# A change to a kernel

A Trainium2 kernel in raw Bass. Each change is traced through the code before it is run; then its result is given, and at the end why.

## The inputs

From the reference program:

~~~python
kernel_name = 'mk_flamingo_gated_d1_seqx_r4_1e1a6c'
~~~

The reference program's inputs, by name, type and shape:

~~~text
x: float32 [8, 256, 512]
ctx_2048: float32 [8, 256, 512]
g_xattn: float32 [1]
g_ffn: float32 [1]
L0_xattn_theta_w: float32 [128, 256]
L0_xattn_theta_b: float32 [128]
L0_xattn_phi_w: float32 [128, 256]
L0_xattn_phi_b: float32 [128]
L0_xattn_g_w: float32 [128, 256]
L0_xattn_g_b: float32 [128]
L0_xattn_ln_gamma: float32 [128, 512]
L0_xattn_ln_beta: float32 [128, 512]
L0_xattn_out_w: float32 [256, 128]
L0_xattn_out_b: float32 [256]
L0_ffn_w1: float32 [2048, 512]
L0_ffn_w2: float32 [2048, 512]
L0_ffn_w3: float32 [512, 2048]
~~~

## The kernel

This version passes the check below. Parts that the changes do not touch are left out, as marked.

~~~python
from contextlib import ExitStack
import concourse.bass as bass
from concourse import mybir
F32 = mybir.dt.float32
BF16 = mybir.dt.bfloat16
F32R = mybir.dt.float32r
ALU = mybir.AluOpType
ACT = mybir.ActivationFunctionType
AX_X = mybir.AxisListType.X
P = 128
ROUND = 1.5 * 2.0 ** 23
LN_EPS = 1e-5
RMS_EPS = 1e-6
QUANT_EPS = 1e-5
QMAX = 127.0
class Tally:
    def __init__(self, sem):
        self.sem, self.n = sem, 0
    def inc(self, ins):
        ins.then_inc(self.sem, 1)
        self.n += 1
    def wait(self, eng):
        eng.wait_ge(self.sem, self.n)
def gated_cross_attention_bitffn(nc, x, ctx_in, pack_a, pack_b, pack_c, w1t, w2t, w3t, out):
    B, D, T = x.shape
    L = pack_b.shape[1] // 4
    FF = w1t.shape[1]
    DH = D // P
    TC = T // P
    NT = B * DH
    NU = NT // 2
    KI = T // P
    KF = FF // P
    FC = FF // 512
    WCOLS = KI * FF
    WCH = WCOLS // 4
    WP = WCOLS // 8
    HF = FF // 2
# ... lines 39 to 44 left out
    with ExitStack() as ctx:
        def sb(name, shape, dt=F32):
            return ctx.enter_context(nc.sbuf_tensor(name, shape, dt))
        def ps(name, shape, dt=F32):
            return ctx.enter_context(nc.psum_tensor(name, shape, dt))
        def sem(name):
            return ctx.enter_context(nc.semaphore(name))
# ... lines 52 to 54 left out
        c_sb = sb("c_sb", [P, 2, DH, T])
        xn = sb("xn", [P, DH, T])
        th = sb("th", [P, 2, T], F32R)
# ... lines 58 to 61 left out
        probT = sb("probT", [P, TC, T])
# ... lines 63 to 66 left out
        theta_w = pa[:, 0:D].rearrange("p (h l) -> p h l", h=DH)
        biases = pa[:, D:D + 3 + DH]
        gates = pa[:, D + 3 + DH:D + 5 + DH]
        phi_w = pb[:, 0:D].rearrange("p (h l) -> p h l", h=DH)
        g_w = pb[:, D:2 * D].rearrange("p (h l) -> p h l", h=DH)
        gam, bet, out_w = pc[:, 0:T], pc[:, T:2 * T], pc[:, 2 * T:2 * T + D]
        tg = sb("tg", [P, 2])
# ... lines 74 to 76 left out
        neghalf = sb("neghalf", [P, 2])
        xst = sb("xst", [P, DH, 6])
        xmv = sb("xmv", [P, DH, 2])
        xve = sb("xve", [P, DH])
        xrs = sb("xrs", [P, DH])
        nmax = sb("nmax", [P, TC])
        esum = sb("esum", [P, TC])
# ... lines 84 to 106 left out
        h_sb = [stage[:, S1 + (4 + 2 * k) * WP:S1 + (6 + 2 * k) * WP] for k in range(2)]
        hq = [prob[:, k, 0:2].rearrange("p a t -> p (a t)").bitcast(BF16) for k in range(2)]
        hT = [prob[:, k, 2:4].rearrange("p a t -> p (a t)").bitcast(BF16) for k in range(2)]
        def turned_h(t):
            if t >= NT - 2:
                return (gs, probT)[t - (NT - 2)][:, 0:2].rearrange("p a t -> p (a t)").bitcast(BF16)
            return hT[t % 2]
        xo = [stage[:, 4 * WP + k * T:4 * WP + (k + 1) * T] for k in range(2)]
        def result(t):
            return c_sb[:, 1, t - (NT - 2)] if t >= NT - 2 else xo[t % 2]
        junk = xn[:, :, :].rearrange("p h t -> p (h t)")
        banks = [ps(f"bank{n}", [P, 512]) for n in range(8)]
        b_th, b_ph, b_g, b_tx, b_st = banks[0], banks[1], banks[2], banks[3], banks[7]
        b_pt = [banks[4], banks[5]]
        def b_turn(i, c):
            return banks[2] if (i, c) == (B - 1, 2) else banks[4] if i == B - 1 and c == 3 else b_pt[c % 2]
        turned_blocks = [probT, wq[:, 2 * WCOLS:2 * WCOLS + 2 * TC * T].bitcast(F32).rearrange("p (q t) -> p q t", q=TC)]
        def by_blocks(i):
            return 1 <= i <= B - 3
        def by_rows(i, part):
            return part.rearrange("l (c m) -> l m c", c=TC) if by_blocks(i) else part
        def turn_no(i, c):
            return c if i == 0 else TC * (i - (B - 3)) + c
        def turned_p(i, c):
            if by_blocks(i):
                return turned_blocks[i % 2][:, :, c * P:(c + 1) * P]
            return c_sb[:, 0, 0] if (i, c) == (B - 1, 2) else probT[:, 0] if i == B - 1 and c == 3 else probT[:, c % 2]
        def b_sc(i, c):
            return banks[(4, 5, 6, 2)[c] if i == 0 else (0, 1, 4 if 2 <= i < B - 1 else 0, 2)[c]]
        def b_total(k):
            return banks[6] if k == 0 else b_st
        def b_out(i, o):
            if i < B - 2:
                return (banks[5], banks[6])[o]
            return ((banks[2], banks[6]), (banks[6], banks[2]))[i - (B - 2)][o]
        b_dn = [banks[3], banks[7]]
        b_last = [banks[7], banks[0]]
        def b_down(t):
            return banks[6] if t == NT - 2 else b_dn[t % 2]
        pair0, pair1, pair2 = (banks[0], banks[1]), (banks[2], banks[6]), (banks[4], banks[5])
        def up_banks(n):
            if n < 8:
                return (pair0, pair2, pair0, pair2, pair0, pair1, pair2, pair0)[n]
            return (pair2, pair0, pair1)[(n - 8) % 3]
        (pa_loaded, pb_loaded, gw_loaded, pc_loaded, xa_loaded, ca_loaded, ident_made, gates_ready, xvar_ready, xrstd_ready, xn_ready, cb_made,
         xc_made, proj_done, th_ready, ph_ready, g_ready, thl_ready, phl_ready, sc_done, smax_ready, exp_done, rsum_ready,
         pnorm_ready, pT_done, pT_ready, tx_done, lmean_ready, mu_done, dev_ready, var_done, txvar_ready, txrstd_ready,
         gam_done, hn_ready, z_ready, out_done, x2_ready, wabs_done, wpart_ready, wtot_done, winv_ready, wround_done,
         wq_done) = [sem(n) for n in (
            "pa_loaded", "pb_loaded", "gw_loaded", "pc_loaded", "xa_loaded", "ca_loaded", "ident_made", "gates_ready", "xvar_ready",
            "xrstd_ready", "xn_ready", "cb_made", "xc_made", "proj_done", "th_ready", "ph_ready", "g_ready", "thl_ready",
            "phl_ready", "sc_done", "smax_ready", "exp_done", "rsum_ready", "pnorm_ready", "pT_done", "pT_ready", "tx_done",
            "lmean_ready", "mu_done", "dev_ready", "var_done", "txvar_ready", "txrstd_ready", "gam_done", "hn_ready",
            "z_ready", "out_done", "x2_ready", "wabs_done", "wpart_ready", "wtot_done", "winv_ready", "wround_done",
            "wq_done")]
        x_loaded = [sem(f"x_loaded{b}") for b in range(B)]
# ... lines 163 to 177 left out
        def piece(k, p):
            at = (k % 2) * WCOLS + p * WP
            return stage[:, at:at + WP]
        @block.sync
        def _(sp):
            def load_x(b):
                sp.dma_start(x2[:, 2 * b * T:2 * (b + 1) * T].rearrange("p (h t) -> p h t", h=DH), x_v[b])\
                    .then_inc(x_loaded[b], 16)
            def load_c(b):
                if b >= 2:
                    sp.wait_ge(xc_made, 2 * (b - 1))
                sp.dma_start(c_sb[:, b % 2], c_v[b]).then_inc(c_loaded[b % 2], 16)
            def load_weight(k, c):
                n = w_views[k].shape[1] // 4
                if k == 2:
                    sp.wait_ge(wq_done, 2 * c + 2)
                dst = stage[:, (k % 2) * WCOLS + c * WCH:(k % 2) * WCOLS + (c + 1) * WCH]
                sp.dma_start(dst.rearrange("p (k f) -> p k f", k=n), w_views[k][:, n * c:n * (c + 1), :])\
                    .then_inc(w_loaded[k % 2][c], 16)
# ... lines 197 to 204 left out
            sp.dma_start(x2[:, 0:T], x_v[0][:, 0]).then_inc(xa_loaded, 16)
            sp.dma_start(c_sb[:, 0, 0], c_v[0][:, 0]).then_inc(ca_loaded, 16)
            sp.dma_start(x2[:, T:2 * T], x_v[0][:, 1]).then_inc(x_loaded[0], 16)
            sp.dma_start(c_sb[:, 0, 1], c_v[0][:, 1]).then_inc(c_loaded[0], 16)
            sp.dma_start(pb[:, 0:D], pack_b[:, 0:D]).then_inc(pb_loaded, 16)
            sp.dma_start(pb[:, D:2 * D], pack_b[:, D:2 * D]).then_inc(gw_loaded, 16)
# ... lines 211 to 242 left out
            def turn_x(u):
                sp.wait_ge(xq_ready, u + 1)
                if u >= 2:
                    sp.wait_ge(up2_done, 8 * (u - 1))
                sp.dma_start_transpose(xT[u % 2].rearrange("p (n r) -> p n r", r=P), xq).then_inc(xT_loaded[u % 2], 16)
# ... lines 248 to 258 left out
            def store(t):
                sp.wait_ge(xo_ready, t + 1)
                sp.dma_start(out_v[:, t:t + 1, :], result(t).rearrange("p (k t) -> p k t", k=1))\
                    .then_inc(xo_free[t % 2], 16)
# ... lines 263 to 279 left out
        def _(pool):
            G = nc.gpsimd
# ... lines 282 to 289 left out
            def power(dst, src):
                return G.tensor_tensor(dst, src, neghalf[:, 0:src.shape[1]], ALU.pow)
            def x_root(i):
                pool.wait_ge(xvar_ready, 2 * i + 2)
                pool.wait_ge(xn_ready, 2 * i)
                link.inc(G.tensor_scalar(xve[:, :], xmv[:, :, 1], LN_EPS, 1.0, ALU.add, ALU.mult))
                link.wait(pool)
                power(xrs[:, :], xve[:, :]).then_inc(xrstd_ready, 1)
            def x_norm(b):
                pool.wait_ge(xrstd_ready, b + 2)
                pool.wait_ge(proj_done, 3 * b)
                for o in range(DH):
                    G.tensor_scalar(xn[:, o], x2[:, (2 * b + o) * T:(2 * b + o + 1) * T], xmv[:, o, 0:1], xrs[:, o:o + 1],
                                    ALU.subtract, ALU.mult).then_inc(xn_ready, 1)
            def x_root_first():
                for o in range(DH):
                    pool.wait_ge(xvar_ready, o + 1)
                    link.inc(G.tensor_scalar(xve[:, o:o + 1], xmv[:, o, 1:2], LN_EPS, 1.0, ALU.add, ALU.mult))
                    link.wait(pool)
                    power(xrs[:, o:o + 1], xve[:, o:o + 1]).then_inc(xrstd_ready, 1)
            def tx_root(i):
                pool.wait_ge(txvar_ready, i + 1)
                power(tsc[:, 5:6], tsc[:, 4:5]).then_inc(txrstd_ready, 1)
            def normalise(i, chunks=TC):
                pool.wait_ge(rsum_ready, i + 1)
                for c in range(chunks):
                    G.tensor_scalar(prob[:, i % 2, c], prob[:, i % 2, c], rsum[:, c:c + 1], 1.0, ALU.mult, ALU.mult)\
                        .then_inc(pnorm_ready, 1)
            def gated_context(i):
                if i < 2:
                    pool.wait_ge(gates_ready, 1)
                if i == 0:
                    pool.wait_ge(xn_ready, DH)
                pool.wait_ge(proj_done, 3 * i + 1)
                for o in range(DH):
                    at = c_sb[:, i % 2, o]
                    G.tensor_scalar(at, at, biases[:, 3 + o:4 + o], tg[:, 0:1], ALU.add, ALU.mult).then_inc(cb_made, 1)
            def weight_round(k, p):
                if p == 0:
                    pool.wait_ge(winv_ready, k + 1)
                G.tensor_scalar(piece(k, p), piece(k, p), winv[:, 0:1], ROUND, ALU.mult, ALU.add).then_inc(wround_done, 1)
            def rounds(k, lo, hi):
                for p in range(lo, hi):
                    weight_round(k, p)
            def prep_root(u):
                fmv, fsc = fmv_u[:, u % 2], fsc_u[:, u % 2]
                pool.wait_ge(fvar_ready, 2 * u + 2)
                link.inc(G.tensor_scalar(fsc[:, 0], fmv[:, :, 1], LN_EPS, 1.0, ALU.add, ALU.mult))
                link.wait(pool)
                link.inc(power(fsc[:, 1], fsc[:, 0]))
                link.wait(pool)
                link.inc(G.tensor_tensor(fsc[:, 4], fmv[:, :, 1], fsc[:, 1], ALU.mult))
                link.wait(pool)
                link.inc(G.tensor_tensor(fsc[:, 5], fsc[:, 4], fsc[:, 1], ALU.mult))
                link.wait(pool)
                link.inc(G.tensor_scalar(fsc[:, 2], fsc[:, 5], RMS_EPS, 1.0, ALU.add, ALU.mult))
                link.wait(pool)
                link.inc(power(fsc[:, 3], fsc[:, 2]))
                link.wait(pool)
                G.tensor_tensor(fsc[:, 7], fsc[:, 1], fsc[:, 3], ALU.mult).then_inc(fr_ready, 1)
            def prep_quant(u):
                y, fsc = y_sb[u % 2], fsc_u[:, u % 2]
                pool.wait_ge(fqs_ready, 2 * u + 2)
                for k in range(2):
                    link.inc(G.tensor_scalar(y[:, k], y[:, k], fsc[:, 11, k:k + 1], ROUND, ALU.mult, ALU.add))
                if u >= 1:
                    pool.wait_ge(xT_loaded[(u - 1) % 2], 16 * ((u - 1) // 2 + 1))
                link.wait(pool)
                G.tensor_scalar(xq, y[:, :, :].rearrange("p k t -> p (k t)"), -ROUND, 1.0, ALU.add, ALU.mult)\
                    .then_inc(xq_ready, 1)
# ... lines 360 to 394 left out
            x_root_first()
            gated_context(0)
            x_root(1)
            for i in range(1, B):
                normalise(i - 1, TC - 1 if i == 1 else TC)
                gated_context(i)
                if i + 1 < B:
                    x_root(i + 1)
                if i == 6:
                    prep_root(0)
                elif i == 7:
                    prep_quant(0)
                if 3 <= i <= 5:
                    rounds((i - 2) // 2, 4 * (i % 2), 4 * (i % 2) + 2)
                if i + 1 < B:
                    x_norm(i + 1)
                if i >= 2:
                    tx_root(i - 2)
                if i == 2:
                    rounds(0, 0, 4)
                elif 3 <= i <= 5:
                    rounds((i - 2) // 2, 4 * (i % 2) + 2, 4 * (i % 2) + 4)
                elif i == 7:
                    prep_root(1)
                    rounds(2, 0, 2)
            normalise(B - 1, 2)
            rounds(2, 2, 3)
            tx_root(B - 2)
            rounds(2, 3, 4)
            prep_quant(1)
            rounds(2, 4, 6)
            tx_root(B - 1)
            rounds(2, 6, 8)
            root_h(0)
            quant_h(0)
            prep_root(2)
            for t in range(2, NT):
                u = t // 2 + 1
                root_h(t - 1)
                quant_h(t - 1)
                if t % 2 == 0 and u < NU:
                    prep_quant(u)
                if t % 2 == 1 and u + 1 < NU:
                    prep_root(u + 1)
            root_last()
        @block.scalar
        def _(act):
            A = nc.scalar
# ... lines 443 to 445 left out
            def weight_abs(k, p):
                if p % 2 == 0 or (k, p) == (0, 3):
                    act.wait_ge(w_loaded[k % 2][p // 2], 16 * (k // 2 + 1))
                at = k * WCOLS + (4 + p % 4 if k == 2 else p) * WP
                if k == 2 and p >= 4:
                    act.wait_ge(wabs_done, 13 + p - 3)
                A.activation(wq[:, at:at + WP], piece(k, p), ACT.Abs, accum_out=wsum[:, k, p:p + 1]).then_inc(wabs_done, 1)
            def weight_sign(k, p):
                act.wait_ge(wround_done, 8 * k + p + 1)
                at = k * WCOLS + p * WP
                A.activation(wq[:, at:at + WP], piece(k, p), ACT.Sign, bias=neground[:, 0:1]).then_inc(wq_done, 1)
            M, S = weight_abs, weight_sign
            weight_work = {
                0: (None,) * 7,
                1: (None, None, None, (M, 0, 3), None, (M, 0, 4), (M, 0, 5)),
                2: ((M, 0, 6), (M, 0, 7), None, (M, 1, 0), (M, 1, 1), (M, 1, 2), (M, 1, 3)),
                3: ((M, 1, 4), (M, 1, 5), (M, 1, 6), (M, 1, 7), None, (S, 0, 0), (S, 0, 1)),
                4: ((S, 0, 2), (S, 0, 3), (S, 0, 4), (S, 0, 5), None, (S, 0, 6), (S, 0, 7)),
                5: ((S, 1, 0), (S, 1, 1), (S, 1, 2), (S, 1, 3), (M, 2, 0), (M, 2, 1), (M, 2, 2)),
                6: ((S, 1, 4), (M, 2, 3), (M, 2, 4), (M, 2, 5), None, (M, 2, 6), (M, 2, 7)),
                7: ((S, 1, 5), (S, 1, 6), (S, 1, 7), None, None, None, None),
            }
            def slot(i, n):
                if weight_work[i][n] is not None:
                    step, k, p = weight_work[i][n]
                    step(k, p)
            def theta_high(i):
                act.wait_ge(proj_done, 3 * i + 1)
                A.activation(by_rows(i, th[:, 0]), b_th[:, :], ACT.Identity, bias=biases[:, 0:1]).then_inc(th_ready, 1)
            def phi_high(i):
                act.wait_ge(proj_done, 3 * i + 2)
                A.activation(ph[:, 0], b_ph[:, :], ACT.Identity, bias=biases[:, 1:2]).then_inc(ph_ready, 1)
            def g_copy(i):
                act.wait_ge(proj_done, 3 * i + 3)
                A.copy(gs[:, i % 2], b_g[:, :]).then_inc(g_ready, 1)
            def relu(i):
                act.wait_ge(hn_ready, i + 1)
                A.activation(hn[:, :], hn[:, :], ACT.Relu).then_inc(z_ready, 1)
            def p_copy(i, c):
                act.wait_ge(pT_done, turn_no(i, c) + 1)
                A.copy(turned_p(i, c), b_turn(i, c)[:, :]).then_inc(pT_ready, 1)
            def exp(i, c):
                act.wait_ge(smax_ready, 4 * i + c + 1)
                A.activation(prob[:, i % 2, c], b_sc(i, c)[:, :], ACT.Exp, bias=nmax[:, c:c + 1],
                             accum_out=esum[:, c:c + 1]).then_inc(exp_done, 1)
            def normalise(i):
                act.wait_ge(rsum_ready, i + 1)
                for c in range(2 if i else 3, TC):
                    at = prob[:, i % 2, c]
                    A.activation(at, at, ACT.Copy, scale=rsum[:, c:c + 1]).then_inc(pnorm_ready, 1)
            def center(u):
                act.wait_ge(fvar_ready, 2 * u + 2)
                if u >= 2:
                    act.wait_ge(xq_ready, u - 1)
                for k in range(2):
                    A.activation(y_sb[u % 2][:, k], x2[:, (2 * u + k) * T:(2 * u + k + 1) * T], ACT.Identity, scale=-1.0,
                                 bias=fmv_u[:, u % 2, k, 0:1]).then_inc(y_ready, 1)
            def silu(t, c):
                n, u, k = 4 * t + c, t // 2, t % 2
                if c == 0 and k == 0:
                    act.wait_ge(s12_ready, 4 * u + 4)
                if n >= 3:
                    act.wait_ge(hm_done, n - 2)
                act.wait_ge(up1_done, n + 1)
                A.activation(sil[n % 3], up_banks(n)[0][:, :], ACT.Silu, scale=s12[:, u % 2, 0, k:k + 1]).then_inc(sil_done, 1)
            def square(t, half):
                act.wait_ge(hm_done, 4 * t + 2 * half + 2)
                if half == 0 and t >= 1:
                    act.wait_ge(hms_ready, t)
                if (t, half) == (1, 1):
# ... lines 516 to 518 left out
            def square_last(part):
                act.wait_ge(hm_done, 4 * (NT - 1) + 3 + part)
                lo = HF + part * 512
                A.activation(junk[:, lo - HF:lo - HF + 512], h_sb[1][:, lo:lo + 512], ACT.Square,
                             accum_out=ssq[:, 1 + part:2 + part]).then_inc(sq_done, 1)
# ... lines 524 to 609 left out
            act.wait_ge(hT_loaded[1][0], 16 * (NU - 1))
            A.activation(hq[1][:, 0:HF], h_sb[1][:, 0:HF], ACT.Identity, bias=neground[:, 0:1]).then_inc(tail_q_ready, 1)
            act.wait_ge(xo_ready, NT + 1)
            act.dma_start(out_v[:, NT - 1, T // 2:T], result(NT - 1)[:, T // 2:T]).then_inc(last_stored, 16)
        @block.vector
        def _(dve):
            V = nc.vector
            link = Tally(dve_chain)
            def x_tile(t):
                return x2[:, t * T:(t + 1) * T]
            def x_stats(b, o):
                if b == 0:
                    dve.wait_ge((xa_loaded, x_loaded[0])[o], 16)
                    link.inc(V.bn_stats(xst[:, o], x_tile(o)))
                    link.wait(dve)
                    V.bn_aggr(xmv[:, o], xst[:, o]).then_inc(xvar_ready, 1)
                    return
                if o == 0:
                    dve.wait_ge(x_loaded[b], 16)
                link.inc(V.bn_stats(xst[:, o], x_tile(2 * b + o)))
                if o == DH - 1:
                    link.wait(dve)
                    dve.wait_ge(xn_ready, 2 * b)
                    for k in range(DH):
                        V.bn_aggr(xmv[:, k], xst[:, k]).then_inc(xvar_ready, 1)
            def x_norm(b):
                dve.wait_ge(xvar_ready, 2 * b + 2)
                if b >= 1:
                    dve.wait_ge(xrstd_ready, b + 2)
                    dve.wait_ge(proj_done, 3 * b)
                for o in range(DH):
                    if b == 0:
                        dve.wait_ge(xrstd_ready, o + 1)
                    V.tensor_scalar(xn[:, o], x_tile(2 * b + o), xmv[:, o, 0:1], xrs[:, o:o + 1], ALU.subtract, ALU.mult)\
                        .then_inc(xn_ready, 1)
            def residual(b):
                for o in range(DH):
                    if b >= 2:
                        dve.wait_ge(xn_ready, 2 * b + 2)
                    dve.wait_ge(cb_made, 2 * b + o + 1)
                    V.tensor_tensor(x_tile(2 * b + o), c_sb[:, b % 2, o], x_tile(2 * b + o), ALU.add).then_inc(xc_made, 1)
            def low_part(i, dst, bank, column, high_ready, low_ready):
                dve.wait_ge(high_ready, i + 1)
                high, low = (by_rows(i, dst[:, part]) if dst is th else dst[:, part] for part in range(2))
                V.scalar_tensor_tensor(low, bank[:, :], biases[:, column:column + 1], high, ALU.add, ALU.subtract)\
                    .then_inc(low_ready, 1)
            def row_max(i, c):
                dve.wait_ge(sc_done, 4 * i + c + 1)
                V.tensor_reduce(nmax[:, c:c + 1], b_sc(i, c)[:, :], AX_X, ALU.max, negate=True).then_inc(smax_ready, 1)
            def sum_inverse(i):
                dve.wait_ge(exp_done, 4 * i + 4)
                if i >= 1:
                    dve.wait_ge(pnorm_ready, 4 * i)
                V.reciprocal(rsum[:, :], esum[:, :]).then_inc(rsum_ready, 1)
            def turn_blocks(i, c):
                dve.wait_ge(pnorm_ready, 4 * i + c + 1)
                if c == 0 and i >= 2:
                    dve.wait_ge(blocks_moved, 256 * (i - 1))
                V.transpose(blocks[:, :].rearrange("p (s k r c) -> p c k s r", s=4, k=TC, c=TC)[:, c],
                            prob[:, i % 2, c].rearrange("p (k s r) -> p k s r", s=4, r=32)).then_inc(blocks_ready, 1)
            def tx_mean(i):
                dve.wait_ge(tx_done, i + 1)
                link.inc(V.bn_stats(tst[:, :], b_tx[:, :]))
                link.wait(dve)
                link.inc(V.bn_aggr(tmv[:, :], tst[:, :]))
                link.wait(dve)
                V.tensor_scalar(tsc[:, 0:1], tmv[:, 0:1], biases[:, 2:3], None, ALU.add).then_inc(lmean_ready, 1)
            def tx_dev(i):
                dve.wait_ge(mu_done, i + 1)
                dve.wait_ge(lmean_ready, i + 1)
                link.inc(V.tensor_scalar(tsc[:, 2:3], b_st[:, 0:1], tsc[:, 0:1], None, ALU.subtract))
                link.inc(V.tensor_scalar(tsc[:, 1:2], b_st[:, 0:1], -1.0, biases[:, 2:3], ALU.mult, ALU.add))
                dve.wait_ge(dve_chain, link.n - 1)
                V.tensor_scalar(tsc[:, 3:4], tsc[:, 2:3], tsc[:, 2:3], tmv[:, 1:2], ALU.mult, ALU.add).then_inc(dev_ready, 1)
            def tx_var(i):
                dve.wait_ge(var_done, i + 1)
                V.tensor_scalar(tsc[:, 4:5], b_st[:, 1:2], LN_EPS, None, ALU.add).then_inc(txvar_ready, 1)
            def tx_gamma(i):
                if i >= 1:
                    dve.wait_ge(out_done, 2 * i)
                link.wait(dve)
                V.scalar_tensor_tensor(hn[:, :], b_tx[:, :], tsc[:, 1:2], gam[:, :], ALU.add, ALU.mult).then_inc(gam_done, 1)
            def tx_norm(i):
                dve.wait_ge(txrstd_ready, i + 1)
                dve.wait_ge(gam_done, i + 1)
                V.scalar_tensor_tensor(hn[:, :], hn[:, :], tsc[:, 5:6], bet[:, :], ALU.mult, ALU.add).then_inc(hn_ready, 1)
            def add_out(i, o):
                dve.wait_ge(out_done, 2 * i + o + 1)
                dve.wait_ge(xc_made, 2 * i + o + 1)
                V.scalar_tensor_tensor(x_tile(2 * i + o), b_out(i, o)[:, :], tg[:, 0:1], x_tile(2 * i + o), ALU.mult, ALU.add)\
                    .then_inc(x2_ready, 1)
            def weight_abs(p):
                dve.wait_ge(w_loaded[0][p // 2], 16)
                link.inc(V.tensor_reduce(wsum[:, 0, p:p + 1], piece(0, p), AX_X, ALU.add, apply_absolute_value=True))
            def weight_part(k):
                dve.wait_ge(wabs_done, 8 * k + 5)
                link.wait(dve)
                V.tensor_reduce(wpart[:, :], wsum[:, k], AX_X, ALU.add).then_inc(wpart_ready, 1)
            def weight_scale(k):
                dve.wait_ge(wtot_done, k + 1)
                link.inc(V.tensor_scalar(wmt[:, :], b_total(k)[:, 4:5], 1.0 / WCOLS, QUANT_EPS, ALU.mult, ALU.max))
                link.wait(dve)
                if k >= 1:
                    dve.wait_ge(wround_done, 8 * k)
                V.reciprocal(winv[:, :], wmt[:, :]).then_inc(winv_ready, 1)
                link.inc(V.tensor_scalar(fk[:, k:k + 1], wmt[:, :], 1.0 / QMAX, tg[:, 1:2] if k == 2 else -1.0, ALU.mult, ALU.mult))
            def row_stats(u, k):
                dve.wait_ge(x2_ready, 2 * u + k + 1)
                link.inc(V.bn_stats(fst_u[:, u % 2, k], x_tile(2 * u + k)))
            def prep_mean(u):
                link.wait(dve)
                for k in range(2):
                    V.bn_aggr(fmv_u[:, u % 2, k], fst_u[:, u % 2, k]).then_inc(fvar_ready, 1)
            def prep_max(u, k):
                dve.wait_ge(y_ready, 2 * u + 1 + k)
                link.inc(V.tensor_reduce(fsc_u[:, u % 2, 6, k:k + 1], y_sb[u % 2][:, k], AX_X, ALU.max,
                                         apply_absolute_value=True))
            def prep_scale(u):
# ... lines 728 to 739 left out
                for w in range(2):
                    for k in range(2):
                        V.tensor_scalar(s12[:, u % 2, w, k:k + 1], fsc[:, 9, k:k + 1], fk[:, w:w + 1], None, ALU.mult)\
                            .then_inc(s12_ready, 1)
            def hmul(t, c):
                n, u, k = 4 * t + c, t // 2, t % 2
                dve.wait_ge(up2_done, n + 1)
                dve.wait_ge(sil_done, n + 1)
                if c == 0 and k == 0:
                    dve.wait_ge(s12_ready, 4 * u + 4)
                if c == 0 and t >= 2:
                    dve.wait_ge(hq_ready, 2 * (t - 1))
                V.scalar_tensor_tensor(h_sb[k][:, c * 512:(c + 1) * 512], up_banks(n)[1][:, :], s12[:, u % 2, 1, k:k + 1],
                                       sil[n % 3], ALU.mult, ALU.mult).then_inc(hm_done, 1)
            def absmax(t, half):
                dve.wait_ge(hm_done, 4 * t + 2 * half + 2)
                link.inc(V.tensor_reduce(m2[:, half:half + 1], h_sb[t % 2][:, half * HF:(half + 1) * HF], AX_X, ALU.max,
                                         apply_absolute_value=True))
            def absmax_last(part):
# ... lines 759 to 763 left out
                if part == 0:
                    link.inc(V.tensor_scalar(hsc[:, 8:9], m2[:, 0:1], m2[:, 1:2], None, ALU.max))
                else:
                    link.inc(V.tensor_scalar(hsc[:, 0:1], m2[:, 2:3], hsc[:, 8:9], None, ALU.max))
            def hidden_max(t):
                link.wait(dve)
                link.inc(V.tensor_scalar(hsc[:, 0:1], m2[:, 0:1], m2[:, 1:2], None, ALU.max))
            def hidden_scale(t):
                dve.wait_ge(hr_ready, t + 1)
# ... lines 773 to 775 left out
                link.inc(V.reciprocal(hsc[:, 6:7], hsc[:, 4:5]))
                link.inc(V.tensor_scalar(dq[:, t % 4:t % 4 + 1], hsc[:, 4:5], fk[:, 2:3], None, ALU.mult))
                dve.wait_ge(dve_chain, link.n - 1)
                V.scalar_tensor_tensor(hsc[:, 5:6], hsc[:, 6:7], QMAX, hsc[:, 3:4], ALU.mult, ALU.mult).then_inc(qs_ready, 1)
            def down(t):
                dve.wait_ge(dn_done, t + 1)
                if 2 <= t < NT - 2:
                    dve.wait_ge(xo_free[t % 2], 16 * (t // 2))
                V.scalar_tensor_tensor(result(t), b_down(t)[:, :], dq[:, t % 4:t % 4 + 1], x_tile(t), ALU.mult, ALU.add)\
                    .then_inc(xo_ready, 1)
            def first_steps(i):
                if i == 1:
                    sum_inverse(0)
                x_stats(i + 1, 0)
                low_part(i, th, b_th, 0, th_ready, thl_ready)
                if i == 0:
                    low_part(0, ph, b_ph, 1, ph_ready, phl_ready)
                x_stats(i + 1, 1)
                if i == 1:
                    low_part(1, ph, b_ph, 1, ph_ready, phl_ready)
                    weight_abs(0)
                row_max(i, 0)
                if i == 0:
                    x_norm(1)
                else:
                    residual(1)
                row_max(i, 1)
                if i == 1:
                    weight_abs(1)
                row_max(i, 2)
                row_max(i, 3)
                if i == 0:
                    residual(0)
                else:
                    weight_abs(2)
            def third_step():
                dve.wait_ge(gates_ready, 1)
                dve.wait_ge(pc_loaded, 16)
                sum_inverse(1)
                tx_mean(0)
                x_stats(3, 0)
                low_part(2, th, b_th, 0, th_ready, thl_ready)
                x_stats(3, 1)
                low_part(2, ph, b_ph, 1, ph_ready, phl_ready)
                tx_dev(0)
                for c in range(TC):
                    turn_blocks(1, c)
                tx_gamma(0)
                weight_part(0)
                row_max(2, 0)
                tx_var(0)
                residual(2)
                row_max(2, 1)
                weight_scale(0)
                row_max(2, 2)
                tx_norm(0)
                row_max(2, 3)
            def later_step(i):
                weight = {4: 1, 7: 2}.get(i)
                if weight is not None:
                    weight_part(weight)
                if i + 1 < B:
                    x_stats(i + 1, 0)
                sum_inverse(i - 1)
                low_part(i, th, b_th, 0, th_ready, thl_ready)
                if i + 1 < B:
                    x_stats(i + 1, 1)
                if weight is not None:
                    weight_scale(weight)
                if by_blocks(i - 1):
                    turn_blocks(i - 1, 0)
                low_part(i, ph, b_ph, 1, ph_ready, phl_ready)
                if by_blocks(i - 1):
                    turn_blocks(i - 1, 1)
                    turn_blocks(i - 1, 2)
                    turn_blocks(i - 1, 3)
                tx_mean(i - 2)
                add_out(i - 3, 0)
                residual(i)
                if i == 4:
                    row_stats(0, 0)
                elif i == 5:
                    row_stats(0, 1)
                    prep_mean(0)
                elif i == 6:
                    row_stats(1, 0)
                elif i == 7:
                    row_stats(1, 1)
                    prep_mean(1)
                    prep_max(0, 0)
                    prep_max(0, 1)
                    prep_scale(0)
                tx_dev(i - 2)
                add_out(i - 3, 1)
                row_max(i, 0)
                tx_gamma(i - 2)
                row_max(i, 1)
                tx_var(i - 2)
                row_max(i, 2)
                row_max(i, 3)
                tx_norm(i - 2)
            for o in range(DH):
                x_stats(0, o)
            x_norm(0)
            for i in range(B):
                if i < 2:
                    first_steps(i)
                elif i == 2:
                    third_step()
                else:
# ... lines 886 to 968 left out
                dve.wait_ge(dn_done, NT + part)
                V.scalar_tensor_tensor(result(NT - 1)[:, lo:hi], bank[:, 0:T // 2], dq[:, 3:4], x_tile(NT - 1)[:, lo:hi], ALU.mult, ALU.add)\
                    .then_inc(xo_ready, 1)
        @block.tensor
        def _(pe):
            mm, tr = nc.tensor.matmul, nc.tensor.transpose
            def theta(i):
                if i == 0:
                    pe.wait_ge(pa_loaded, 16)
                elif i == 1:
                    pe.wait_ge(thl_ready, 1)
                else:
                    pe.wait_ge(exp_done, 4 * i - 1 if i == 2 else 4 * i - 3)
                if i >= 1:
                    pe.wait_ge(c_loaded[i % 2], 16 * (i // 2 + 1))
                for h in range(DH):
                    if i == 0:
                        pe.wait_ge((ca_loaded, c_loaded[0])[h], 16)
                    last = mm(b_th[:, :], theta_w[:, h], c_sb[:, i % 2, h], start=h == 0, stop=h == DH - 1)
                last.then_inc(proj_done, 1)
            def phi(i):
                if i == 0:
                    pe.wait_ge(pb_loaded, 16)
                elif i == 1:
                    pe.wait_ge(phl_ready, 1)
                elif i >= 3:
                    pe.wait_ge(exp_done, 4 * i - 2)
                for h in range(DH):
                    if i == 0 or h == 0:
                        pe.wait_ge(xn_ready, h + 1 if i == 0 else 2 * i + 2)
                    last = mm(b_ph[:, :], phi_w[:, h], xn[:, h], start=h == 0, stop=h == DH - 1)
                last.then_inc(proj_done, 1)
            def g(i):
                if i == 0:
                    pe.wait_ge(gw_loaded, 16)
                else:
                    pe.wait_ge(exp_done, 4 * i)
                for c in range(TC):
                    for h in range(DH):
                        last = mm(b_g[:, c * P:(c + 1) * P], xn[:, h, c * P:(c + 1) * P], g_w[:, h],
                                  start=h == 0, stop=h == DH - 1)
                last.then_inc(proj_done, 1)
            def scores(i, c):
                if c == 0:
                    pe.wait_ge(thl_ready, i + 1)
                    pe.wait_ge(phl_ready, i + 1)
                elif c == 2 and i in (1, B - 1):
                    pe.wait_ge(exp_done, 4 * i + 1)
                elif c == 3:
                    pe.wait_ge(g_ready, i + 1)
                for n, (a, b) in enumerate(((0, 0), (0, 1), (1, 0))):
                    last = mm(b_sc(i, c)[:, :], th[:, a, c * P:(c + 1) * P], ph[:, b], start=n == 0, stop=n == 2)
                last.then_inc(sc_done, 1)
            def turn_p(i, c):
                if i == 0 and c == 0:
                    pe.wait_ge(ident_made, 5)
                if c == 0:
                    pe.wait_ge(pnorm_ready, 4 * i + 4)
                if (i, c) == (B - 1, 2):
                    pe.wait_ge(exp_done, 4 * B)
                elif turn_no(i, c) >= 2:
                    pe.wait_ge(pT_ready, turn_no(i, c) - 1 if (i, c) != (B - 1, 3) else 2 * TC + 1)
                if c == 1 and i >= 2:
                    pe.wait_ge(x2_ready, 2 * (i - 2) + 1)
                for tc in range(TC):
                    last = tr(b_turn(i, c)[:, tc * P:(tc + 1) * P], prob[:, i % 2, tc, c * P:(c + 1) * P], ident[:, :])
                last.then_inc(pT_done, 1)
            def values(i, c):
                if by_blocks(i):
                    pe.wait_ge(blocks_moved, 256 * i)
                else:
                    pe.wait_ge(pT_ready, turn_no(i, c) + 1)
                if c == 0 and i >= 1:
                    pe.wait_ge(gam_done, i)
                last = mm(b_tx[:, :], gs[:, i % 2, c * P:(c + 1) * P], turned_p(i, c), start=c == 0, stop=c == TC - 1)
                if c == TC - 1:
                    last.then_inc(tx_done, 1)
            def out_proj(i, o):
                if i == 0:
                    pe.wait_ge(*((pc_loaded, 16), (winv_ready, 1))[o])
                if i == B - 1 and o == 0:
                    pe.wait_ge(hm_done, 6)
                if o == 0 and i == B - 2:
                    pe.wait_ge(exp_done, 4 * B)
                elif i >= 1 and (o, i) != (1, B - 1):
                    pe.wait_ge(x2_ready, 2 * i if o == 1 or i == B - 1 else 2 * i - 1)
                if o == 0:
                    pe.wait_ge(z_ready, i + 1)
                mm(b_out(i, o)[:, :], out_w[:, o * P:(o + 1) * P], hn[:, :], start=True, stop=True).then_inc(out_done, 1)
            def mean_mm(i, weight=None):
                pe.wait_ge(lmean_ready, i + 1)
                if i >= 1:
                    pe.wait_ge(txvar_ready, i)
                if weight is not None:
                    pe.wait_ge(winv_ready, weight + 1)
                mm(b_st[:, 0:1], avg[:, :], tsc[:, 0:1], start=True, stop=True).then_inc(mu_done, 1)
            def var_mm(i):
                pe.wait_ge(dev_ready, i + 1)
                mm(b_st[:, 1:2], avg[:, :], tsc[:, 3:4], start=True, stop=True).then_inc(var_done, 1)
            def weight_total(k, i):
                pe.wait_ge(wpart_ready, k + 1)
                if i >= 3:
                    pe.wait_ge(txvar_ready, i - 2)
                mm(b_total(k)[:, 4:5], avg[:, :], wpart[:, :], start=True, stop=True).then_inc(wtot_done, 1)
            def up(t, c):
                n = 4 * t + c
                if n == 0:
                    pe.wait_ge(exp_done, 4 * B - 1)
                    pe.wait_ge(wq_done, 16)
                elif n == 1:
                    pe.wait_ge(pT_ready, 3 * TC)
                elif n == 5:
                    pe.wait_ge(exp_done, 4 * B)
                    pe.wait_ge(x2_ready, 2 * (B - 1))
                elif n == 10:
                    pe.wait_ge(x2_ready, 2 * B)
                else:
                    pe.wait_ge(hm_done, {2: 1, 3: 2, 4: 3, 6: 4, 7: 5, 8: 7, 9: 8}.get(n, n - 2))
                if c == 0 and t % 2 == 0:
                    pe.wait_ge(xT_loaded[(t // 2) % 2], 16 * (t // 4 + 1))
                turned = xT[(t // 2) % 2]
                for w, (bank, done) in enumerate(zip(up_banks(n), (up1_done, up2_done))):
                    for q in range(KI):
                        at = w * WCOLS + q * FF + c * 512
                        row = ((t % 2) * KI + q) * P
                        last = mm(bank[:, :], turned[:, row:row + P], wq[:, at:at + 512], start=q == 0, stop=q == KI - 1)
                    last.then_inc(done, 1)
            def down(t):
                if t == 0:
                    pe.wait_ge(gam_done, B)
                    pe.wait_ge(wq_done, 24)
                elif t == 1:
                    pe.wait_ge(txvar_ready, B)
                elif t == NT - 2:
                    pe.wait_ge(hm_done, 4 * NT)
                else:
                    pe.wait_ge(xo_ready, t - 1)
                for q in range(KF):
# ... lines 1107 to 1109 left out
                    at = 2 * WCOLS + q * T
                    last = mm(b_down(t)[:, :], turned_h(t)[:, q * P:(q + 1) * P], wq[:, at:at + T],
                              start=q == 0, stop=q == KF - 1)
                last.then_inc(dn_done, 1)
            def down_last():
                pe.wait_ge(xo_ready, NT - 2)
                pe.wait_ge(hm_done, 4 * NT)
                for half in range(2):
                    pe.wait_ge(hT_loaded[1][half], 16 * NU)
                    for part, bank in enumerate(b_last):
                        for q in range(half * KF // 2, (half + 1) * KF // 2):
                            at = 2 * WCOLS + q * T + part * T // 2
                            last = mm(bank[:, 0:T // 2], turned_h(NT - 1)[:, q * P:(q + 1) * P], wq[:, at:at + T // 2],
                                      start=q == 0, stop=q == KF - 1)
                        if half == 1:
                            last.then_inc(dn_done, 1)
            pe.wait_ge(ident_made, 1)
            for _ in range(8):
                mm(b_st[:, 0:P], avg[:, :], avg[:, :], start=True, stop=True)
            for i in range(B):
                theta(i)
                if i in (4, 7):
                    weight_total({4: 1, 7: 2}[i], i)
                phi(i)
                if i >= 3:
                    for c in range(TC):
                        values(i - 2, c)
                    out_proj(i - 3, 0)
                g(i)
                if i >= 2:
                    mean_mm(i - 2, {4: 1, 7: 2}.get(i))
                if i >= 3:
                    out_proj(i - 3, 1)
                turned = i - 1 if i in (1, B - 1) else None
                if turned is not None:
                    turn_p(turned, 0)
                scores(i, 0)
                if turned is not None:
                    turn_p(turned, 1)
                if turned == 0:
                    values(0, 0)
                scores(i, 1)
                if i >= 2:
                    var_mm(i - 2)
                if i == 2:
                    weight_total(0, 2)
                if turned == 0:
                    turn_p(0, 2)
                    values(0, 1)
                scores(i, 2)
                if turned == 0:
                    turn_p(0, 3)
                    values(0, 2)
                elif turned is not None:
                    values(turned, 0)
                    turn_p(turned, 2)
                    values(turned, 1)
                    turn_p(turned, 3)
                scores(i, 3)
                if turned == 0:
                    values(0, 3)
                elif turned is not None:
                    values(turned, 2)
                    values(turned, 3)
            out_proj(B - 3, 0)
            up(0, 0)
            out_proj(B - 3, 1)
            mean_mm(B - 2)
            turn_p(B - 1, 0)
            turn_p(B - 1, 1)
            turn_p(B - 1, 2)
            var_mm(B - 2)
            values(B - 1, 0)
            turn_p(B - 1, 3)
            values(B - 1, 1)
            values(B - 1, 2)
            values(B - 1, 3)
            up(0, 1)
            out_proj(B - 2, 0)
            up(0, 2)
            mean_mm(B - 1)
            out_proj(B - 2, 1)
            var_mm(B - 1)
            up(0, 3)
            up(1, 0)
            up(1, 1)
            up(1, 2)
            up(1, 3)
            out_proj(B - 1, 0)
            out_proj(B - 1, 1)
            for t in range(2, NT):
                for c in range(FC):
                    up(t, c)
                if t < NT - 2:
                    down(t - 2)
# ... lines 1205 to 1207 left out
def kernel(**inputs):
# ... lines 1209 to 1212 left out
    def by_row(w):
        return np.transpose(np.asarray(w).reshape(P, -1, P), (2, 1, 0)).reshape(P, -1)
    biases = np.concatenate([inputs[p + n] for n in ("theta_b", "phi_b", "g_b", "out_b")])
    gates = np.concatenate([inputs["g_xattn"], inputs["g_ffn"]])
    arrays = {
        "x": inputs["x"], "ctx_in": inputs["ctx_2048"],
        "pack_a": np.concatenate([by_row(inputs[p + "theta_w"]), np.transpose(biases.reshape(-1, P)),
                                  np.broadcast_to(gates, (P, 2))], axis=1),
        "pack_b": np.concatenate([by_row(inputs[p + "phi_w"]), by_row(inputs[p + "g_w"])], axis=1),
# ... lines 1222 to 1227 left out
    args = [nc.dram_tensor(f"{name}_dram", a.shape, mybir.dt.from_np(a.dtype), kind="ExternalInput").ap()
            for name, a in arrays.items()]
    out = nc.dram_tensor("out_dram", arrays["x"].shape, F32, kind="ExternalOutput").ap()
# ... lines 1231 to 1234 left out
~~~

## The check

Each version is built for the chip and then run in the instruction-level simulator with its race detector on. The run must end, and the outputs must be finite and agree with the reference within bounds. A version can fail by a data race, a semaphore race, a deadlock, NaN or inf, wrong values, a read of memory that it has not written, or a refusal by the build. The simulator fills memory that was never written with NaN and refuses most reads of bytes that still belong to an earlier tile.

## Change 1, to the kernel above

~~~diff
--- before.py
+++ after.py
@@ -116,8 +116,10 @@
             return c_sb[:, 1, t - (NT - 2)] if t >= NT - 2 else xo[t % 2]
         junk = xn[:, :, :].rearrange("p h t -> p (h t)")
         banks = [ps(f"bank{n}", [P, 512]) for n in range(8)]
-        b_th, b_ph, b_g, b_tx, b_st = banks[0], banks[1], banks[2], banks[3], banks[7]
+        b_ph, b_g, b_tx, b_st = banks[1], banks[2], banks[3], banks[7]
         b_pt = [banks[4], banks[5]]
+        def b_th(i):
+            return banks[4 if i in (2, 4, 6) else 0]
         def b_turn(i, c):
             return banks[2] if (i, c) == (B - 1, 2) else banks[4] if i == B - 1 and c == 3 else b_pt[c % 2]
         turned_blocks = [probT, wq[:, 2 * WCOLS:2 * WCOLS + 2 * TC * T].bitcast(F32).rearrange("p (q t) -> p q t", q=TC)]
@@ -130,9 +132,11 @@
         def turned_p(i, c):
             if by_blocks(i):
                 return turned_blocks[i % 2][:, :, c * P:(c + 1) * P]
-            return c_sb[:, 0, 0] if (i, c) == (B - 1, 2) else probT[:, 0] if i == B - 1 and c == 3 else probT[:, c % 2]
+            return probT[:, c]
         def b_sc(i, c):
-            return banks[(4, 5, 6, 2)[c] if i == 0 else (0, 1, 4 if 2 <= i < B - 1 else 0, 2)[c]]
+            if i == 0:
+                return banks[(4, 5, 6, 2)[c]]
+            return (b_th(i), b_ph, banks[5 if 2 <= i < B - 1 else 0], b_g)[c]
         def b_total(k):
             return banks[6] if k == 0 else b_st
         def b_out(i, o):
@@ -404,16 +408,14 @@
                     prep_root(0)
                 elif i == 7:
                     prep_quant(0)
-                if 3 <= i <= 5:
-                    rounds((i - 2) // 2, 4 * (i % 2), 4 * (i % 2) + 2)
+                if 3 <= i <= 6:
+                    rounds((i - 3) // 2, 4 * ((i - 3) % 2), 4 * ((i - 3) % 2) + 2)
                 if i + 1 < B:
                     x_norm(i + 1)
                 if i >= 2:
                     tx_root(i - 2)
-                if i == 2:
-                    rounds(0, 0, 4)
-                elif 3 <= i <= 5:
-                    rounds((i - 2) // 2, 4 * (i % 2) + 2, 4 * (i % 2) + 4)
+                if 3 <= i <= 6:
+                    rounds((i - 3) // 2, 4 * ((i - 3) % 2) + 2, 4 * ((i - 3) % 2) + 4)
                 elif i == 7:
                     prep_root(1)
                     rounds(2, 0, 2)
@@ -458,12 +460,12 @@
             weight_work = {
                 0: (None,) * 7,
                 1: (None, None, None, (M, 0, 3), None, (M, 0, 4), (M, 0, 5)),
-                2: ((M, 0, 6), (M, 0, 7), None, (M, 1, 0), (M, 1, 1), (M, 1, 2), (M, 1, 3)),
-                3: ((M, 1, 4), (M, 1, 5), (M, 1, 6), (M, 1, 7), None, (S, 0, 0), (S, 0, 1)),
-                4: ((S, 0, 2), (S, 0, 3), (S, 0, 4), (S, 0, 5), None, (S, 0, 6), (S, 0, 7)),
-                5: ((S, 1, 0), (S, 1, 1), (S, 1, 2), (S, 1, 3), (M, 2, 0), (M, 2, 1), (M, 2, 2)),
-                6: ((S, 1, 4), (M, 2, 3), (M, 2, 4), (M, 2, 5), None, (M, 2, 6), (M, 2, 7)),
-                7: ((S, 1, 5), (S, 1, 6), (S, 1, 7), None, None, None, None),
+                2: ((M, 0, 6), (M, 0, 7), (M, 1, 0), (M, 1, 1), (M, 1, 2), (M, 1, 3), None),
+                3: ((M, 1, 4), (M, 1, 5), (M, 1, 6), (M, 1, 7), (S, 0, 0), (S, 0, 1), None),
+                4: ((S, 0, 2), (S, 0, 3), (S, 0, 4), (S, 0, 5), (S, 0, 6), (S, 0, 7), None),
+                5: ((M, 2, 0), (M, 2, 1), (M, 2, 2), (M, 2, 3), (S, 1, 0), (S, 1, 1), None),
+                6: ((M, 2, 4), (M, 2, 5), (M, 2, 6), (M, 2, 7), (S, 1, 2), (S, 1, 3), None),
+                7: ((S, 1, 4), (S, 1, 5), (S, 1, 6), (S, 1, 7), None, None, None),
             }
             def slot(i, n):
                 if weight_work[i][n] is not None:
@@ -471,7 +473,7 @@
                     step(k, p)
             def theta_high(i):
                 act.wait_ge(proj_done, 3 * i + 1)
-                A.activation(by_rows(i, th[:, 0]), b_th[:, :], ACT.Identity, bias=biases[:, 0:1]).then_inc(th_ready, 1)
+                A.activation(by_rows(i, th[:, 0]), b_th(i)[:, :], ACT.Identity, bias=biases[:, 0:1]).then_inc(th_ready, 1)
             def phi_high(i):
                 act.wait_ge(proj_done, 3 * i + 2)
                 A.activation(ph[:, 0], b_ph[:, :], ACT.Identity, bias=biases[:, 1:2]).then_inc(ph_ready, 1)
@@ -787,7 +789,7 @@
                 if i == 1:
                     sum_inverse(0)
                 x_stats(i + 1, 0)
-                low_part(i, th, b_th, 0, th_ready, thl_ready)
+                low_part(i, th, b_th(i), 0, th_ready, thl_ready)
                 if i == 0:
                     low_part(0, ph, b_ph, 1, ph_ready, phl_ready)
                 x_stats(i + 1, 1)
@@ -814,30 +816,28 @@
                 sum_inverse(1)
                 tx_mean(0)
                 x_stats(3, 0)
-                low_part(2, th, b_th, 0, th_ready, thl_ready)
+                low_part(2, th, b_th(2), 0, th_ready, thl_ready)
                 x_stats(3, 1)
                 low_part(2, ph, b_ph, 1, ph_ready, phl_ready)
                 tx_dev(0)
                 for c in range(TC):
                     turn_blocks(1, c)
                 tx_gamma(0)
-                weight_part(0)
                 row_max(2, 0)
                 tx_var(0)
                 residual(2)
                 row_max(2, 1)
-                weight_scale(0)
                 row_max(2, 2)
                 tx_norm(0)
                 row_max(2, 3)
             def later_step(i):
-                weight = {4: 1, 7: 2}.get(i)
+                weight = {3: 0, 5: 1, 7: 2}.get(i)
                 if weight is not None:
                     weight_part(weight)
                 if i + 1 < B:
                     x_stats(i + 1, 0)
                 sum_inverse(i - 1)
-                low_part(i, th, b_th, 0, th_ready, thl_ready)
+                low_part(i, th, b_th(i), 0, th_ready, thl_ready)
                 if i + 1 < B:
                     x_stats(i + 1, 1)
                 if weight is not None:
@@ -978,13 +978,13 @@
                 elif i == 1:
                     pe.wait_ge(thl_ready, 1)
                 else:
-                    pe.wait_ge(exp_done, 4 * i - 1 if i == 2 else 4 * i - 3)
+                    pe.wait_ge(exp_done, 4 * i - 7 if i > 2 else 4)
                 if i >= 1:
                     pe.wait_ge(c_loaded[i % 2], 16 * (i // 2 + 1))
                 for h in range(DH):
                     if i == 0:
                         pe.wait_ge((ca_loaded, c_loaded[0])[h], 16)
-                    last = mm(b_th[:, :], theta_w[:, h], c_sb[:, i % 2, h], start=h == 0, stop=h == DH - 1)
+                    last = mm(b_th(i)[:, :], theta_w[:, h], c_sb[:, i % 2, h], start=h == 0, stop=h == DH - 1)
                 last.then_inc(proj_done, 1)
             def phi(i):
                 if i == 0:
@@ -1014,6 +1014,8 @@
                     pe.wait_ge(phl_ready, i + 1)
                 elif c == 2 and i in (1, B - 1):
                     pe.wait_ge(exp_done, 4 * i + 1)
+                elif c == 2 and i >= 3:
+                    pe.wait_ge(x2_ready, 2 * (i - 3) + 1)
                 elif c == 3:
                     pe.wait_ge(g_ready, i + 1)
                 for n, (a, b) in enumerate(((0, 0), (0, 1), (1, 0))):
@@ -1050,6 +1052,8 @@
                     pe.wait_ge(hm_done, 6)
                 if o == 0 and i == B - 2:
                     pe.wait_ge(exp_done, 4 * B)
+                elif o == 0 and i < B - 3:
+                    pe.wait_ge(exp_done, 4 * i + 11)
                 elif i >= 1 and (o, i) != (1, B - 1):
                     pe.wait_ge(x2_ready, 2 * i if o == 1 or i == B - 1 else 2 * i - 1)
                 if o == 0:
@@ -1128,8 +1132,8 @@
                 mm(b_st[:, 0:P], avg[:, :], avg[:, :], start=True, stop=True)
             for i in range(B):
                 theta(i)
-                if i in (4, 7):
-                    weight_total({4: 1, 7: 2}[i], i)
+                if i in (3, 5, 7):
+                    weight_total({3: 0, 5: 1, 7: 2}[i], i)
                 phi(i)
                 if i >= 3:
                     for c in range(TC):
@@ -1137,7 +1141,7 @@
                     out_proj(i - 3, 0)
                 g(i)
                 if i >= 2:
-                    mean_mm(i - 2, {4: 1, 7: 2}.get(i))
+                    mean_mm(i - 2, {3: 0, 5: 1, 7: 2}.get(i))
                 if i >= 3:
                     out_proj(i - 3, 1)
                 turned = i - 1 if i in (1, B - 1) else None
@@ -1149,10 +1153,6 @@
                 if turned == 0:
                     values(0, 0)
                 scores(i, 1)
-                if i >= 2:
-                    var_mm(i - 2)
-                if i == 2:
-                    weight_total(0, 2)
                 if turned == 0:
                     turn_p(0, 2)
                     values(0, 1)
@@ -1161,20 +1161,22 @@
                     turn_p(0, 3)
                     values(0, 2)
                 elif turned is not None:
+                    turn_p(turned, 2)
                     values(turned, 0)
-                    turn_p(turned, 2)
                     values(turned, 1)
                     turn_p(turned, 3)
+                if i >= 2:
+                    var_mm(i - 2)
                 scores(i, 3)
                 if turned == 0:
                     values(0, 3)
                 elif turned is not None:
                     values(turned, 2)
                     values(turned, 3)
+            up(0, 0)
             out_proj(B - 3, 0)
-            up(0, 0)
+            mean_mm(B - 2)
             out_proj(B - 3, 1)
-            mean_mm(B - 2)
             turn_p(B - 1, 0)
             turn_p(B - 1, 1)
             turn_p(B - 1, 2)
~~~

### Trace

**Step 1. Hunks in order.** The guards fit B = 8, T = 512, TC = 4.
- `b_th` becomes a function: bank 4 for i = 2, 4, 6, else bank 0.
- `turned_p` outside blocks is `probT[:, c]`; `c_sb[:, 0, 0]` leaves.
- `b_sc` for i >= 1: c = 0 uses `b_th(i)`; c = 2 uses bank 5 for i = 2..6, else 0.
- Pool `rounds`: weight 0 in trips 3, 4; weight 1 in trips 5, 6.
- ACT `weight_work` is rearranged.
- DVE: `weight_part`/`weight_scale` run for 0, 1, 2 in trips 3, 5, 7. `low_part` and `theta_high` take `b_th(i)`.
- PE: the `theta` wait is `exp_done` 4 at i = 2, 4i-7 later. `scores(i,2)` gains an `x2_ready` wait, `out_proj(i,0)` an `exp_done` wait.
- PE order: `weight_total` at 3, 5, 7; `var_mm` after `scores(i,2)`; `turn_p(6,2)` before `values(6,0)`; `up(0,0)` before `out_proj(5,0)`; `mean_mm(6)` before `out_proj(5,1)`.

**Step 2. Is bank 4 free at each `theta`?**
- theta(2): `scores(0,0)` was read by exp number 1, and the wait is 4. `turn_p(0,0)` and `turn_p(0,2)` also used bank 4; `values(0,3)` waits `pT_ready` 4 earlier on PE, so all four copies have finished.
- theta(4): waits 9, which is exp(2,0), the last reader.
- theta(6): waits 17, which is exp(4,0).
- `turn_p(6,0)`: `g(7)` waited `exp_done` 28, past exp(6,0) = 25.

**Step 3. Is bank 0 free?** theta(3) waits only 5, while exp(1,2), which reads bank 0, is number 7. `g(2)` already waited `exp_done` 8 on PE. theta(5) waits 13 = exp(3,0); theta(7) waits 21 = exp(5,0). The DVE row maxima precede each exp through `smax_ready`. These are enough.

**Step 4. What did the old wait of theta(2), 7, also protect?** phi(2) writes bank 1, and `phi` has no exp wait at i = 2. Bank 1 holds `scores(1,1)`, read by exp(1,1), number 6. `xn_ready` 6 comes from Pool's `x_norm(2)`, which does not depend on that exp. `scores(1,2)` gives only 5. The remaining link is `values(0,3)` with `pT_ready` 4. `p_copy(0,3)` is an ACT instruction, and ACT is strict FIFO. It needs `turn_p(0,3)`, which PE issues after `scores(1,2)`. If ACT issues exp(1,1) before `p_copy(0,3)`, the bank is safe. The ACT main sequence is left out. PE's order, `scores(1,1)`, `turn_p(0,2)`, `scores(1,2)`, `turn_p(0,3)`, makes that placement natural, but no printed line proves it. This stays the thinnest point among the waits.

**Step 5. Bank 5.** scores(2,2): `turn_p(0,1)` and `turn_p(0,3)` were copied by `pT_ready` 4. scores(3,2): `out_proj(0,0)` was written in the same trip, and `x2_ready` 1 is `add_out(0,0)`. At i = 6 the wait is 7 = `add_out(3,0)`. In reverse, `out_proj(0,0)` waits 11 = exp(2,2) and `out_proj(4,0)` waits 27 = exp(6,2). The replaced `x2_ready` 2i-1 is covered: for `out_proj(1,0)`, `scores(3,2)` had waited 1. `out_proj(5,0)` keeps `x2_ready` 9 and follows `g(7)` and the waits of `values(6,3)`. `turn_p(7,1)` waits `x2_ready` 11, the reader of `out_proj(5,0)`.

**Step 6. Can the moved `var_mm` deadlock?** DVE reaches `tx_var(i-2)` after `row_max(i,1)`. PE now needs `scores(i,2)` first. At i = 3 that needs `add_out(0,0)`, earlier on DVE. At i = 2 it has no extra wait. At i = 7 it needs exp(7,0), fed by `row_max(7,0)`, and `values(6,1)` needs `pT_ready` 6, an ACT copy. Only if ACT put exp(7,2) before `p_copy(6,1)` would a cycle appear; that order is unseen. `turn_p(6,2)` itself waits `pT_ready` 5, the copy out of bank 4.

**Step 7. Weight 0 in trip 3.** `weight_part(0)` waits `wabs_done` 5, all issued by trip 2. `weight_total(0,3)` waits `wpart_ready` 1 and `txvar_ready` 1, given in trip 2. It writes bank 6 column 4. `mean_mm(1, 0)` and `out_proj(0,1)` wait `winv_ready` 1, after the read, so bank 6 is reused safely. Weight 1: `wabs_done` 13 is reached in trip 3; `weight_total(1,5)` waits `txvar_ready` 3 from trip 4, and `mean_mm(3, 1)` waits `winv_ready` 2.

**Step 8. Rounds and signs.** `weight_scale(1)` waits `wround_done` 8, and Pool's trip 4 ends at 8. `weight_scale(2)` waits 16, reached in Pool's trip 6. `S(0,0)` in trip 3 needs Pool's first half, fed by `winv_ready` 1. `S(0,6)` in trip 4, slot 4, needs `rounds(0,6,8)`, behind `tx_root(2)`, hence `tx_var(2)`. That needs Pool's `normalise(3)` and ACT's `relu(1)`, but no exp of trip 4. Slot positions are left out, so a deadlock is only conceivable. `M(2,0)` in trip 5 waits for a load gated by `wq_done` 2, reached in trip 3. `M(2,4)` still waits `wabs_done` 14, matching 5 + 8 + 1. Signs stay ordered 0..7, so `wq_done` 16 still means both weights.

**Step 9. `probT[:, 2]` and `[:, 3]`.** They are allocated, and `turned_blocks[0]` uses them for i = 2, 4. `values(4, c)` finishes on PE in trip 6 before any `turn_p(6, c)`, and MATMULs complete in program order, so `pT_done` covers that reuse. `values(6, c)` precedes the turns of 7. The first blocks moved into probT, i = 2, come long after `values(0,3)`; `move_blocks`' waits are partly left out. Whether xT, xq or `y_sb` alias these slots, or stage pieces whose signs are now later, cannot be read from the printed lines.

**Step 10. Tail.** `up(0,0)` uses banks 0 and 1 and waits `exp_done` 31, `wq_done` 16 and `xT_loaded`; none needs `out_proj(5,0)`. `mean_mm(6)` needs `lmean_ready` 7 from `tx_mean(6)`, whose `tx_done` 7 was produced by `values(6,3)`. It would hang only if unseen DVE lines put `add_out(5,1)` before `tx_mean(6)`; the in-loop order is `tx_mean` first.

**Step 11. Weighing.** No printed line gives a definite fault. The riskiest access is phi(2) on bank 1, ordered by `values(0,3)`'s wait on `pT_ready` through ACT's FIFO order; after it come a possible unseen alias and a slot deadlock. The new waits carry exactly the counts each bank needs, so the forecast is that the check is passed.

Verdict before the run: it passes the check (chance of passing: 66 in 100).

### Result

The version passed the check.

## Why change 1 passed

A near version deadlocked:

~~~text
DeadlockException: Deadlock detected!
simulate(): machine quiescent with 28 timeline(s) still parked — deadlock:
  core 0 I-1019: parked on SemWait { wait: SyncWait { sync_type: semaphore, id: 142, ant_name: Some("wround_done"), wait_mode: sem_ge_imm, wait_value: Some(7), wait_reg: None }, receive_overhead_ns: 8 }
  core 0 I-120: parked on SemWait { wait: SyncWait { sync_type: semaphore, id: 183, ant_name: Some("blocks_ready"), wait_mode: sem_ge_imm, wait_value: Some(12), wait_reg: None }, receive_overhead_ns: 0 }
[cut]
~~~

From that version to this one:

~~~diff
--- before.py
+++ after.py
@@ -133,5 +133,5 @@
             if by_blocks(i):
                 return turned_blocks[i % 2][:, :, c * P:(c + 1) * P]
-            return c_sb[:, 0, 0] if (i, c) == (B - 1, 2) else probT[:, 0] if i == B - 1 and c == 3 else probT[:, c % 2]
+            return probT[:, c]
         def b_sc(i, c):
             if i == 0:
@@ -832,5 +832,5 @@
                 row_max(2, 3)
             def later_step(i):
-                weight = {3: 0, 4: 1, 7: 2}.get(i)
+                weight = {3: 0, 5: 1, 7: 2}.get(i)
                 if weight is not None:
                     weight_part(weight)
@@ -1133,6 +1133,6 @@
             for i in range(B):
                 theta(i)
-                if i in (3, 4, 7):
-                    weight_total({3: 0, 4: 1, 7: 2}[i], i)
+                if i in (3, 5, 7):
+                    weight_total({3: 0, 5: 1, 7: 2}[i], i)
                 phi(i)
                 if i >= 3:
@@ -1142,5 +1142,5 @@
                 g(i)
                 if i >= 2:
-                    mean_mm(i - 2, {3: 0, 4: 1, 7: 2}.get(i))
+                    mean_mm(i - 2, {3: 0, 5: 1, 7: 2}.get(i))
                 if i >= 3:
                     out_proj(i - 3, 1)
~~~

The riskiest place is where `weight_scale(1)` sits relative to the later rounds. It waits `wround_done` 8. Pool now does `rounds(0, 4, 6)` in trip 4, then `x_norm(5)`, then `tx_root(2)`, and only after that `rounds(0, 6, 8)`. `tx_root(2)` waits `txvar_ready` 3, which `tx_var(2)` gives late in DVE's trip 4.

The line `weight = {3: 0, 5: 1, 7: 2}.get(i)` puts `weight_scale(1)` in trip 5, after that `tx_var(2)`. Likewise `weight_scale(2)` in trip 7 waits for 16, which Pool reaches in trip 6 after `tx_var(4)`. PE's `weight_total` and `mean_mm` use the same trips.

The near version had `{3: 0, 4: 1, 7: 2}`. DVE then stopped in trip 4 at `wround_done` 8, ahead of `tx_var(2)`. Pool held at `tx_root(2)` with six rounds done, so the cycle closed. The `turned_p` hunk changes only where the turned copies land; it alters no wait, so it plays no part in this deadlock.

The message fits: the wait for `wround_done` 7 is likely `weight_sign(0, 6)`. The wait for `blocks_ready` 12 needs all four `turn_blocks(3, c)`, which follow `weight_scale(1)` on DVE. Before change 1 the trip 4 placement was safe, because Pool finished weight 0 in trip 3. The rule comes from the code: in-order queues and these counts.

On a chip. No chip run of this version is shown, and a pass in the simulator leaves that open.

The trace in hindsight. The forecast was right. Step 11 overstates with "exactly the counts each bank needs": `theta(3)` waits 5, while bank 0 needs exp number 7, and step 3 rightly takes that cover from `g(2)`'s wait on 8. Step 8 holds the deciding fact: `weight_scale(1)` needs 8 and "Pool's trip 4 ends at 8". It also names the link "behind `tx_root(2)`, hence `tx_var(2)`". It does not join them to say that trip 4 would deadlock and trip 5 does not, and step 11 ranks `phi(2)` on bank 1 as the riskiest place instead. Steps 4, 6, 8, 9 and 10 left points open on unprinted lines: ACT's order, slot positions, aliases and DVE's tail. The pass settles them for the simulator: no race was reported on bank 1, no slot or tail deadlock arose, and the values agreed. Which unseen line orders exp(1,1) before `phi(2)` remains unshown.

To carry over. When work is moved to later trips on one engine, recount each wait on its total, and check that the waiting engine does not owe that producer an earlier signal, as DVE owes Pool `txvar_ready`, further down the same trip.
